# A change to a kernel

A Trainium2 kernel in Tile for eight cores. Each change is traced through the code before it is run; then its result is given, and at the end why.

## The inputs

From the reference program:

~~~python
kernel_name = 'mk_flamingo_gated_d2_seqx_r4_7fe27d'
~~~

The reference program's inputs, by name, type and shape, before any split over the cores:

~~~text
x: bfloat16 [32, 100, 256]
ctx_1024: bfloat16 [32, 361, 256]
g_xattn: bfloat16 [2]
g_ffn: bfloat16 [2]
L0_xattn_Q_weight: bfloat16 [256, 256]
L0_xattn_K_weight: bfloat16 [256, 256]
L0_xattn_V_weight: bfloat16 [256, 256]
L0_xattn_Q_A: bfloat16 [16, 256]
L0_xattn_Q_B: bfloat16 [256, 16]
L0_xattn_K_A: bfloat16 [16, 256]
L0_xattn_K_B: bfloat16 [256, 16]
L0_xattn_V_A: bfloat16 [16, 256]
L0_xattn_V_B: bfloat16 [256, 16]
L0_xattn_O_weight: bfloat16 [256, 256]
L0_ffn_gate_w: bfloat16 [8, 256]
L0_ffn_gate_b: bfloat16 [8]
L0_ffn_w1: bfloat16 [8, 1024, 256]
L0_ffn_b1: bfloat16 [8, 1024]
L0_ffn_w2: bfloat16 [8, 256, 1024]
L0_ffn_b2: bfloat16 [8, 256]
L1_ffn_w1: bfloat16 [1024, 256]
L1_ffn_b1: bfloat16 [1024]
L1_ffn_w2: bfloat16 [256, 1024]
L1_ffn_b2: bfloat16 [256]
L1_ffn_gamma: bfloat16 [256]
L1_ffn_beta: bfloat16 [256]
~~~

## The kernel

This version passes the check below.

~~~python
from contextlib import ExitStack
from concourse import mybir
import concourse.bass as bass
ET = mybir.EngineType
ALU = mybir.AluOpType
AF = mybir.ActivationFunctionType
AX = mybir.AxisListType
BF = mybir.dt.bfloat16
F16 = mybir.dt.float16
F32 = mybir.dt.float32
I32 = mybir.dt.int32
U32 = mybir.dt.uint32
CORES = ("core_a", "core_b", "hbm")
GROUPS = [list(range(8))]
T = 100
NB = 4
NT = T * NB
D = 256
H = 1024
NE = 8
KS = [(0, 128), (128, 128), (256, 105)]
SK = 361
EPS = 1e-5
RND = 1536.0
def input_shard_spec():
    return {
        "x": (CORES, None, None),
        "ctx_1024": (CORES, None, None),
        "L0_ffn_w1": (CORES, None, None),
        "L0_ffn_w2": (CORES, None, None),
        "L1_ffn_w1": (CORES, None),
        "L1_ffn_w2": (None, CORES),
    }
def kernel(tc, ins, outs):
    nc = tc.nc
    V, S, G, PE = nc.vector, nc.scalar, nc.gpsimd, nc.tensor
    with tc.sbuf_pool(name="sb", bufs=1) as sb, tc.sbuf_pool(name="wk", bufs=4) as wk:
        early = ExitStack()
        late = ExitStack()
        ps1 = ExitStack()
        ea = early.enter_context(tc.sbuf_pool(name="ea", bufs=1))
        pT = ps1.enter_context(tc.psum_pool(name="pT", bufs=3))
        pM = ps1.enter_context(tc.psum_pool(name="pM", bufs=3))
        pA = ps1.enter_context(tc.psum_pool(name="pA", bufs=1))
        def tpsum(dt):
            n = 512 if dt == F32 else 1024
            return pT.tile([128, n], dt, name="tp", tag="tp")
        def mpsum():
            return pM.tile([128, 512], F32, name="mm", tag="mm")
        small = pA.tile([128, 512], F32, name="small", tag="small")
        spare = pA.tile([128, 512], F32, name="spare", tag="spare")
        def apsum():
            return spare
        order = ExitStack()
        order.enter_context(tc.manual_schedule(engines={ET.PE, ET.Pool, ET.DVE, ET.Activation}))
        onesb = sb.tile([128, 128], BF, name="onesb")
        V.memset(onesb[:], 1.0)
        idb = sb.tile([128, 128], BF, name="idb")
        G.affine_select(out=idb[:], in_=onesb[:], compare_op=ALU.is_equal, fill=0.0, base=0, pattern=[[1, 128]], channel_multiplier=-1)
        cen = sb.tile([128, 2, D + 1], BF, name="cen")
        V.memset(cen[:, :, 0:D], -1.0 / D)
        V.memset(cen[:, :, D:D + 1], 1.0 / D)
        for k in range(2):
            G.affine_select(out=cen[:, k, k * 128:(k + 1) * 128], in_=cen[:, k, k * 128:(k + 1) * 128], compare_op=ALU.not_equal, fill=1.0 - 1.0 / D, base=0, pattern=[[1, 128]], channel_multiplier=-1)
        negh = sb.tile([128, 4], F32, name="negh")
        V.memset(negh[:], -0.5)
        onesf = sb.tile([128, 128], F32, name="onesf")
        V.memset(onesf[:], 1.0)
        cs = sb.tile([128, 33], F32, name="cs")
        V.memset(cs[:, 0:1], -200.0)
        xs = sb.tile([128, 2, 2 * NT], BF, name="xs")
        yTs = [sb.tile([128, 2, NT], BF, name=f"yT{i}") for i in range(3)]
        b1r = sb.tile([128, H], BF, name="b1r")
        hmT = [sb.tile([128, T], BF, name=f"hmT{i}") for i in range(3)]
        ld = nc.sync.dma_start
        xb = sb.tile([T, NB, D], BF, name="xb")
        w1n = ea.tile([128, 8, D], BF, name="w1n")
        w2n = ea.tile([128, 2, H], BF, name="w2n")
        w1s = ea.tile([128, D], BF, name="w1s")
        w2s = ea.tile([128, 2, 128], BF, name="w2s")
        cb = sb.tile([128, NB, 3, D], BF, name="cb")
        gts = sb.tile([128, 4], BF, name="gts")
        gw = sb.tile([8, D], BF, name="gw")
        gb = sb.tile([128, 8], BF, name="gb")
        b1n = sb.tile([8, H], BF, name="b1n")
        b2n = sb.tile([8, D], BF, name="b2n")
        gaB = sb.tile([128, D], BF, name="gaB")
        beB = sb.tile([128, D], BF, name="beB")
        b2B = sb.tile([128, D], BF, name="b2B")
        wqkvo, lA, lB, lBT = {}, {}, {}, {}
        for n in "QKV":
            lA[n] = ea.tile([128, D], BF, name="lA" + n)
            lBT[n] = ea.tile([128, D], BF, name="lBT" + n)
            V.memset(lA[n][:], 0.0)
            V.memset(lBT[n][:], 0.0)
        for n in "QKV":
            lB[n] = ea.tile([128, 2, 16], BF, name="lB" + n)
        def load_w(n):
            wqkvo[n] = ea.tile([128, 2, D], BF, name="w" + n)
            ld(out=wqkvo[n][:], in_=ins[f"L0_xattn_{n}_weight"].rearrange("(k p) e -> p k e", p=128))
        def load_lw(n):
            ld(out=lB[n][:], in_=ins[f"L0_xattn_{n}_B"].rearrange("(k p) r -> p k r", p=128))
            load_w(n)
            ld(out=lA[n][0:16, :], in_=ins[f"L0_xattn_{n}_A"][:, :])
        load_lw("Q")
        ld(out=xb[:], in_=ins["x"].rearrange("b t d -> t b d"))
        load_lw("K")
        ld(out=w1n[:], in_=ins["L0_ffn_w1"][0].rearrange("(a p) d -> p a d", p=128))
        ld(out=gts[:, 0:2], in_=ins["g_xattn"][:].partition_broadcast(128))
        ld(out=gts[:, 2:4], in_=ins["g_ffn"][:].partition_broadcast(128))
        load_lw("V")
        load_w("O")
        ld(out=w1s[:], in_=ins["L1_ffn_w1"][:, :])
        ld(out=w2s[:], in_=ins["L1_ffn_w2"].rearrange("(k p) h -> p k h", p=128))
        ld(out=gw[:], in_=ins["L0_ffn_gate_w"][:, :])
        ld(out=gb[:], in_=ins["L0_ffn_gate_b"][:].partition_broadcast(128))
        ld(out=w2n[:], in_=ins["L0_ffn_w2"][0].rearrange("(a p) d -> p a d", p=128))
        for t_, n in ((b1n, "L0_ffn_b1"), (b2n, "L0_ffn_b2")):
            ld(out=t_[:], in_=ins[n][:, :])
        V.memset(xs[:, :, NT:2 * NT], 0.0)
        V.memset(b1r[:], 0.0)
        for t_ in hmT:
            V.memset(t_[:], 0.0)
        ld(out=b1r[0:2, :], in_=ins["L1_ffn_b1"][:].partition_broadcast(2))
        for t_, n in ((gaB, "L1_ffn_gamma"), (beB, "L1_ffn_beta"), (b2B, "L1_ffn_b2")):
            ld(out=t_[:], in_=ins[n][:].partition_broadcast(128))
        G.memset(yTs[0][:], 0.0)
        for b in range(2):
            G.dma_start(out=cb[:, b, 0:2], in_=ins["ctx_1024"][b, 0:256].rearrange("(k p) e -> p k e", p=128))
        G.dma_start(out=cb[0:105, :, 2], in_=ins["ctx_1024"][:, 256:361].rearrange("b p e -> p b e"))
        for b in range(2, NB):
            G.dma_start(out=cb[:, b, 0:2], in_=ins["ctx_1024"][b, 0:256].rearrange("(k p) e -> p k e", p=128))
        def warm(n, pool=None):
            ps = (pool or apsum)()
            for _ in range(n):
                PE.matmul(ps[:, 0:128], onesb[:], onesb[:], start=True, stop=True)
        warm(24)
        wsend = ea.tile([128, 4, 1024], BF, name="wsend")
        wall = [sb.tile([128, 8, 1024], BF, name=f"wall{i}") for i in range(4)]
        asend = sb.tile([128, 2], F32, name="asend")
        aall = sb.tile([128, 8, 2], F32, name="aall")
        lsend = ea.tile([128, 512], BF, name="lsend")
        lw = sb.tile([128, 8, 512], BF, name="lw")
        mine = sb.tile([T, NB, D], BF, name="mine")
        coll = ExitStack()
        cc = coll.enter_context(tc.collective(replica_groups=GROUPS, shared_outs=[w[:] for w in wall] + [aall[:], lw[:]], sems=6))
        def send(dst, src, i):
            return cc.remote_dma_broadcast_einops(dst, src, remote_sem=cc.sems[i], repeat="R p f -> S p R f")
        xT = ea.tile([128, 2, NT], BF, name="xT")
        st = sb.tile([T, NB, 6], F32, name="bnst")
        mv0 = sb.tile([T, NB, 2], F32, name="mv0")
        r0 = sb.tile([T, NB], F32, name="r0")
        incs = [None] * 4
        def x_t(k):
            ps = tpsum(BF)
            for b in range(NB):
                PE.transpose(ps[:, b * T:(b + 1) * T], xb[:, b, k * 128:(k + 1) * 128], idb[0:T, 0:T])
            S.copy(xT[:, k], ps[:, 0:NT])
        def w1_part(half, cp):
            ps = tpsum(BF)
            for k in range(2):
                for i in range(4):
                    PE.transpose(ps[:, (k * 4 + i) * 128:(k * 4 + i + 1) * 128], w1n[:, half * 4 + i, k * 128:(k + 1) * 128], idb[:])
            cp(wsend[:, half], ps[:])
        def w2_part(dt_, cp):
            ps = tpsum(BF)
            for ht in range(8):
                PE.transpose(ps[:, ht * 128:(ht + 1) * 128], w2n[:, dt_, ht * 128:(ht + 1) * 128], idb[:])
            cp(wsend[:, 2 + dt_], ps[:])
        def send_w(i):
            incs[i] = send(wall[i][:], wsend[:, i], i)
        wc, lm = {}, {}
        def lora_t(n):
            ps = tpsum(BF)
            for k in range(2):
                PE.transpose(ps[0:16, k * 128:(k + 1) * 128], lB[n][:, k], idb[:])
            S.copy(lBT[n][0:16, :], ps[0:16, 0:256])
        def lora_m(n, add=True):
            lm[n] = mpsum()
            for k in range(2):
                if add:
                    PE.matmul(lm[n][:, k * 256:(k + 1) * 256], idb[:], wqkvo[n][:, k], start=True, stop=False)
                PE.matmul(lm[n][:, k * 256:(k + 1) * 256], lBT[n][:, k * 128:(k + 1) * 128], lA[n][:, :], start=not add, stop=True)
            wc[n] = ea.tile([128, 2, D], BF, name="wc" + n)
        rsB = ea.tile([128, 2, 128], BF, name="rsB")
        def lora_q():
            m = lm["Q"]
            rs = wk.tile([128, 2], F32, name="rs")
            for k in range(2):
                V.scalar_tensor_tensor(out=wc["Q"][:, k], in0=m[:, k * 256:(k + 1) * 256], scalar=1.0, in1=wqkvo["Q"][:, k], op0=ALU.mult, op1=ALU.add, accum_out=rs[:, k:k + 1])
            for k in range(2):
                V.tensor_scalar(rsB[:, k], onesb[:], rs[:, k:k + 1], -1.0 / D, ALU.mult, ALU.mult)
        def lora_kv(n):
            S.copy(wc[n][:].rearrange("p k e -> p (k e)"), lm[n][:])
        def prod(dst, l, r, extra=None):
            m = mpsum()
            for e in range(2):
                for f in range(2):
                    PE.matmul(m[:, e * 256:(e + 1) * 256], l[:, f, e * 128:(e + 1) * 128], r[:, f], start=(f == 0), stop=(f == 1 and extra is None))
                for f in range(2 if extra is not None else 0):
                    PE.matmul(m[:, e * 256:(e + 1) * 256], extra[:, f], r[:, f], start=False, stop=(f == 1))
            return lambda: S.copy(dst[:].rearrange("p k e -> p (k e)"), m[:])
        cT = [ea.tile([128, 2, SK], BF, name=f"cT{b}") for b in range(NB)]
        def ctx_t(b, cp):
            ps = tpsum(BF)
            for e in range(2):
                for kt, (k0, kn) in enumerate(KS):
                    PE.transpose(ps[:, e * 512 + k0:e * 512 + k0 + kn], cb[0:kn, b, kt, e * 128:(e + 1) * 128], idb[0:kn, 0:kn])
            cp(cT[b][:], ps[:].rearrange("p (e k) -> p e k", e=2)[:, :, 0:SK])
        Mw = ea.tile([128, 2, D], BF, name="Mw")
        qm = ea.tile([128, 2, NT], BF, name="qm")
        r16 = sb.tile([T, NB], F32, name="r16")
        r16n = sb.tile([T, NB], F32, name="r16n")
        tg = sb.tile([128, 4], F32, name="tg")
        ss = sb.tile([T, NB], F32, name="ss")
        at = [ea.tile([T, SK], BF, name=f"at{b}") for b in range(NB)]
        sm = {}
        def qm_k(k, cp):
            m = mpsum()
            for e in range(2):
                PE.matmul(m[:, 0:NT], Mw[:, e, k * 128:(k + 1) * 128], xT[:, e], start=(e == 0), stop=(e == 1))
            cp(qm[:, k], m[:, 0:NT])
        def score_mm(b):
            m = sm[b] = mpsum()
            for e in range(2):
                PE.matmul(m[0:T, 0:SK], qm[:, e, b * T:(b + 1) * T], cT[b][:, e], start=(e == 0), stop=(e == 1))
        def score_sm(b):
            m = sm[b]
            mx = wk.tile([T, 1], F32, name="mx")
            V.tensor_reduce(mx[:], m[0:T, 0:SK], AX.X, ALU.max)
            V.tensor_tensor(mx[:], mx[:], r16n[:, b:b + 1], ALU.mult)
            S.activation(at[b][:], m[0:T, 0:SK], AF.Exp, bias=mx[:], scale=r16[:, b:b + 1], accum_out=ss[:, b:b + 1])
        def score(b):
            score_mm(b)
            score_sm(b)
        def norm(b):
            sc = wk.tile([T, 1], F32, name="sc")
            V.reciprocal(sc[:], ss[:, b:b + 1])
            V.tensor_scalar(at[b][:], at[b][:], sc[:], tg[0:T, 0:1], ALU.mult, ALU.mult)
        def split(src, shape, name):
            hl = ea.tile([shape[0], 2] + shape[1:], BF, name=name)
            V.tensor_copy(hl[:, 0], src)
            V.tensor_tensor(hl[:, 1], src, hl[:, 0], ALU.subtract)
            return hl
        def gproj(l, r, name):
            m = mpsum()
            for f in range(2):
                for i in range(2):
                    for d in range(2):
                        PE.matmul(m[:, f * 8:(f + 1) * 8], l[:, d, f * 128:(f + 1) * 128], r[:, i, d], start=(i == 0 and d == 0), stop=(i == 1 and d == 1))
            return split(m[:, 0:16].rearrange("p (f e) -> p f e", f=2), [128, 2, 8], name)
        lora_t("Q")
        warm(5)
        lora_m("Q", add=False)
        lora_t("K")
        warm(3)
        lora_m("K")
        lora_q()
        lora_kv("K")
        x_t(0)
        x_t(1)
        warm(4)
        for b in range(NB):
            V.bn_stats(st[:, b], xb[:, b])
        prod(Mw, wc["Q"], wc["K"], rsB)()
        for b in range(NB):
            V.bn_aggr(mv0[:, b], st[:, b])
        G.tensor_scalar(r16[:], mv0[:, :, 1], float(D), D * EPS, ALU.mult, ALU.add)
        G.tensor_tensor(r16[:], r16[:], negh[0:T, :], ALU.pow)
        ctx_t(0, V.tensor_copy)
        ctx_t(1, V.tensor_copy)
        V.tensor_reduce(asend[:, 0:1], w1s[:], AX.X, ALU.add, apply_absolute_value=True)
        ctx_t(2, S.copy)
        S.activation(tg[:], gts[:], AF.Tanh)
        qm_k(0, S.copy)
        qm_k(1, V.tensor_copy)
        V.tensor_reduce(asend[:, 1:2], w2s[:].rearrange("p a b -> p (a b)"), AX.X, ALU.add, apply_absolute_value=True)
        ctx_t(3, S.copy)
        w1_part(0, V.tensor_copy)
        V.tensor_scalar(r16n[:], r16[:], -1.0, None, ALU.mult)
        lora_t("V")
        ps = tpsum(BF)
        for k in range(2):
            for f in range(2):
                PE.transpose(ps[:, (k * 2 + f) * 128:(k * 2 + f + 1) * 128], wqkvo["O"][:, f, k * 128:(k + 1) * 128], idb[:])
        woT = ea.tile([128, 2, D], BF, name="woT")
        S.copy(woT[:].rearrange("p k e -> p (k e)"), ps[:, 0:512])
        gwc = ea.tile([8, D], F32, name="gwc")
        gws = sb.tile([8, 1], F32, name="gws")
        gwh = ea.tile([8, 2, D], BF, name="gwh")
        gT = ea.tile([128, 2, 2, 8], BF, name="gT")
        score(0)
        score(1)
        V.tensor_reduce(gws[:], gw[:], AX.X, ALU.add)
        score(2)
        score_mm(3)
        lora_m("V")
        lora_kv("V")
        norm(0)
        score_sm(3)
        idh = sb.tile([128, 128], F16, name="idh")
        G.tensor_copy(idh[:], idb[:])
        triu = sb.tile([128, 128], BF, name="triu")
        G.affine_select(out=triu[:], in_=onesb[:], compare_op=ALU.is_gt, fill=0.0, base=0, pattern=[[1, 128]], channel_multiplier=-1)
        iot8 = sb.tile([128, 8], F32, name="iot8")
        G.iota(iot8[:], [[1, 8]], base=0, channel_multiplier=0, allow_small_or_imprecise_dtypes=True)
        iotp = sb.tile([128, NT], BF, name="iotp")
        G.iota(iotp[:], [[1, NT]], base=-200, channel_multiplier=0, allow_small_or_imprecise_dtypes=True)
        hold = sb.tile([1, 8], F32, name="hold")
        G.tensor_scalar(hold[:], gb[0:1, :], 1.0, None, ALU.mult)
        inc_a = send(aall[:], asend[:], 4)
        send_w(0)
        G.tensor_scalar(gws[:], gws[:], -1.0 / D, None, ALU.mult)
        G.tensor_scalar(gwc[:], gw[:], gws[:], 16.0, ALU.add, ALU.mult)
        G.tensor_copy(gwh[:, 0], gwc[:])
        G.tensor_tensor(gwh[:, 1], gwc[:], gwh[:, 0], ALU.subtract)
        x1 = sb.tile([T, NB, D], BF, name="x1")
        xc = sb.tile([T, NB, D + 1], BF, name="xc")
        s1 = sb.tile([T, NB], F32, name="s1")
        q1 = sb.tile([T, NB], F32, name="q1")
        nm1 = sb.tile([T, NB], F32, name="nm1")
        aT, ac, aps, acm = {}, {}, {}, {}
        def attn_t(b):
            ps = aps[b] = tpsum(BF)
            for kt, (k0, kn) in enumerate(KS):
                PE.transpose(ps[0:kn, kt * T:(kt + 1) * T], at[b][:, k0:k0 + kn], idb[0:T, 0:T])
        def attn_a(b):
            ps = aps[b]
            aT[b] = wk.tile([128, 3, T], BF, name="aT")
            V.tensor_copy(aT[b][:, 0:2].rearrange("p a b -> p (a b)"), ps[:, 0:2 * T])
            V.tensor_copy(aT[b][0:105, 2], ps[0:105, 2 * T:3 * T])
        def attn_b(b):
            m = acm[b] = mpsum()
            for e in range(2):
                for kt, (k0, kn) in enumerate(KS):
                    PE.matmul(m[:, e * T:(e + 1) * T], cb[0:kn, b, kt, e * 128:(e + 1) * 128], aT[b][0:kn, kt], start=(kt == 0), stop=(kt == 2))
        def attn_e(b):
            ac[b] = wk.tile([128, 2, T], BF, name="ac_")
            S.copy(ac[b][:].rearrange("p a b -> p (a b)"), acm[b][:, 0:2 * T])
        def att_l(b):
            n = 0
            for l, r in ((xT[:, :, b * T:(b + 1) * T], gT), (ac[b][:], ng)):
                for e in range(2):
                    PE.matmul(small[0:T, b * 16:(b + 1) * 16].rearrange("p (i e) -> p i e", i=2), l[:, e], r[:, :, e], start=(n == 0), stop=(n == 3))
                    n += 1
        Nw = ea.tile([128, 2, D], BF, name="Nw")
        def attn_c(b):
            m = mpsum()
            for e in range(2):
                PE.matmul(m[0:T, 0:D], ac[b][:, e], Nw[:, e], start=(e == 0), stop=(e == 1))
            V.scalar_tensor_tensor(out=x1[:, b], in0=m[0:T, 0:D], scalar=1.0, in1=xb[:, b], op0=ALU.mult, op1=ALU.add, accum_out=s1[:, b:b + 1])
            V.tensor_scalar(nm1[:, b:b + 1], s1[:, b:b + 1], -1.0 / D, None, ALU.mult)
        def attn_q(b):
            jk = wk.tile([T, D], BF, name="jk", bufs=2)
            S.activation(jk[:], x1[:, b], AF.Square, bias=nm1[:, b:b + 1], accum_out=q1[:, b:b + 1])
        mab = sb.tile([128, 2], F32, name="mab")
        sw = sb.tile([128, 2], F32, name="sw")
        qk = sb.tile([128, 2], F32, name="qk")
        asum = sb.tile([128, 2], F32, name="asum")
        qw = ea.tile([128, 2, D], BF, name="qw")
        def l1_a():
            cc.wait_inc(cc.sems[4], inc_a, acquire=[aall[:]])
            V.tensor_reduce(asum[:], aall[:].rearrange("p r c -> p c r"), AX.X, ALU.add)
            PE.matmul(small[:, 64:66], onesf[:], asum[:], start=True, stop=True)
        def l1_b1():
            V.tensor_scalar(mab[:], small[:, 64:66], 1.0 / (H * D), EPS, ALU.mult, ALU.max)
            V.reciprocal(sw[:], mab[:])
            V.tensor_scalar(qk[:], mab[:], tg[:, 3:4], None, ALU.mult)
        def l1_b2():
            V.tensor_scalar(qw[:, 0], w1s[:], sw[:, 0:1], 192.0, ALU.mult, ALU.add)
            V.tensor_scalar(qw[:, 1], w2s[:].rearrange("p a b -> p (a b)"), sw[:, 1:2], 192.0, ALU.mult, ALU.add)
            V.tensor_scalar(qw[:], qw[:], 191.0, 193.0, ALU.max, ALU.min)
        def l1_c():
            ps = pY.tile([128, 1024], BF, name="my", tag="my")
            for i in range(4):
                PE.transpose(ps[:, i * 128:(i + 1) * 128], qw[:, i // 2, (i % 2) * 128:(i % 2 + 1) * 128], idb[:])
            V.tensor_scalar(lsend[:], ps[:, 0:512], 192.0, None, ALU.subtract)
        psw = tpsum(BF)
        for k in range(2):
            for i in range(4):
                PE.transpose(psw[:, (k * 4 + i) * 128:(k * 4 + i + 1) * 128], w1n[:, 4 + i, k * 128:(k + 1) * 128], idb[:])
        attn_t(0)
        nw_e = prod(Nw, wc["V"], woT)
        attn_a(0)
        norm(1)
        attn_b(0)
        S.copy(wsend[:, 1, 0:512], psw[:, 0:512])
        norm(2)
        V.tensor_copy(wsend[:, 1, 512:1024], psw[:, 512:1024])
        send_w(1)
        nw_e()
        attn_e(0)
        attn_t(1)
        attn_a(1)
        norm(3)
        attn_c(0)
        attn_b(1)
        attn_t(2)
        attn_e(1)
        attn_a(2)
        attn_q(0)
        attn_c(1)
        attn_b(2)
        attn_e(2)
        attn_t(3)
        attn_a(3)
        ps = tpsum(BF)
        for i in range(2):
            for k in range(2):
                PE.transpose(ps[:, (i * 2 + k) * 8:(i * 2 + k + 1) * 8], gwh[:, i, k * 128:(k + 1) * 128], idb[0:8, 0:8])
        V.tensor_copy(gT[:].rearrange("p i k e -> p (i k e)"), ps[:, 0:32])
        attn_q(1)
        attn_c(2)
        attn_b(3)
        attn_e(3)
        uT = gproj(wqkvo["O"], gT, "uT")
        attn_q(2)
        attn_c(3)
        attn_q(3)
        ng = gproj(wc["V"], uT, "ng")
        l1_a()
        w2_part(0, V.tensor_copy)
        send_w(2)
        for b in range(NB):
            att_l(b)
        l1_b1()
        r1 = sb.tile([T, NB], F32, name="r1")
        lg = sb.tile([T, NB, 8], F32, name="lg")
        lg4 = small[0:T, 0:64].rearrange("p (b i e) -> p b i e", b=NB, i=2)
        m8 = sb.tile([T, NB, 8], F32, name="m8")
        i8 = sb.tile([T, NB, 8], U32, name="i8")
        tg1 = sb.tile([128, 1], F32, name="tg1")
        Gm = sb.tile([128, NB, 2, D], BF, name="Gm")
        def gate_a(lo, hi):
            G.tensor_scalar(r1[:, lo:hi], q1[:, lo:hi], D * EPS, None, ALU.add)
            G.tensor_tensor(r1[:, lo:hi], r1[:, lo:hi], negh[0:T, lo:hi], ALU.pow)
            V.tensor_copy(lg[:, lo:hi], lg4[:, lo:hi, 1])
            V.tensor_tensor(lg[:, lo:hi], lg[:, lo:hi], lg4[:, lo:hi, 0], ALU.add)
        def gate_b(lo, hi):
            V.tensor_tensor(lg[:, lo:hi], lg[:, lo:hi], r1[:, lo:hi].unsqueeze(2).to_broadcast([T, hi - lo, 8]), ALU.mult)
            V.tensor_tensor(lg[:, lo:hi], lg[:, lo:hi], gb[0:T].unsqueeze(1).to_broadcast([T, hi - lo, 8]), ALU.add)
            for b in range(lo, hi):
                V.max(out=m8[:, b], in_=lg[:, b])
            for b in range(lo, hi):
                V.max_index(out=i8[:, b], in_max=m8[:, b], in_values=lg[:, b])
        gm = {}
        def gmat(b):
            m = gm[b] = mpsum()
            for d in range(2):
                for kt, (k0, kn) in enumerate(KS):
                    PE.matmul(m[:, d * 256:(d + 1) * 256], cb[0:kn, b, kt, d * 128:(d + 1) * 128], cb[0:kn, b, kt], start=(kt == 0), stop=(kt == 2))
        def gmat_e(b):
            S.activation(Gm[:, b].rearrange("p a b -> p (a b)"), gm[b][:], AF.Copy, scale=tg1[:])
        V.tensor_scalar(tg1[:], tg[:, 1:2], 16.0 / T, None, ALU.mult)
        G.tensor_scalar(xc[:, :, D], nm1[:], -1.0, None, ALU.mult)
        gate_a(0, 3)
        gate_a(3, 4)
        gate_b(0, 3)
        def xc_(b):
            S.activation(xc[:, b, 0:D], x1[:, b], AF.Identity, bias=nm1[:, b:b + 1])
        gmat(0)
        gmat_e(0)
        xc_(0)
        gmat(1)
        gmat_e(1)
        xc_(1)
        psw = tpsum(BF)
        for ht in range(8):
            PE.transpose(psw[:, ht * 128:(ht + 1) * 128], w2n[:, 1, ht * 128:(ht + 1) * 128], idb[:])
        gmat(2)
        b1T = sb.tile([128, 10, 8], F32, name="b1T")
        psb = tpsum(BF)
        for h in range(10):
            src = b1n[:, h * 128:(h + 1) * 128] if h < 8 else b2n[:, (h - 8) * 128:(h - 7) * 128]
            PE.transpose(psb[:, h * 8:(h + 1) * 8], src, idb[0:8, 0:8])
        gate_b(3, 4)
        ex = sb.tile([T, NB, 8], F32, name="ex")
        i2 = sb.tile([T, NB, 2], F32, name="i2")
        es = sb.tile([T, NB], F32, name="es")
        w_ = sb.tile([T, NB], F32, name="w_")
        p1 = sb.tile([T, NB], F32, name="p1")
        oh = sb.tile([T, NE, NB], BF, name="oh")
        t1 = sb.tile([T, NE, NB], F32, name="t1")
        reg = sb.tile([1, 16], I32, name="reg")
        nn = sb.tile([1, 8], F32, name="nn")
        pos = sb.tile([T, NB], F32, name="pos")
        V.tensor_tensor(ex[:], m8[:], m8[:, :, 0:1].to_broadcast([T, NB, 8]), ALU.subtract)
        V.tensor_copy(i2[:], i8[:, :, 0:2])
        V.scalar_tensor_tensor(out=es[:], in0=ex[:, :, 1], scalar=-87.3, in1=i2[:, :, 1], op0=ALU.is_gt, op1=ALU.mult)
        V.tensor_tensor(es[:], es[:], i2[:, :, 0], ALU.max)
        V.tensor_tensor(oh[:], es[:].unsqueeze(1).to_broadcast([T, NE, NB]), iot8[0:T].unsqueeze(2).to_broadcast([T, NE, NB]), ALU.is_equal)
        S.activation(ex[:], ex[:], AF.Exp)
        pc = small[:, 128:192]
        PE.matmul(pc[:, 0:32], onesb[0:T, :], oh[:].rearrange("p e b -> p (e b)"), start=True, stop=True)
        PE.matmul(pc[0:T, 32:64], triu[0:T, 0:T], oh[:].rearrange("p e b -> p (e b)"), start=True, stop=True)
        S.copy(wsend[:, 3], psw[:])
        send_w(3)
        gmat(3)
        xc_(2)
        xc_(3)
        S.copy(b1T[:].rearrange("p k e -> p (k e)"), psb[:, 0:80])
        gmat_e(2)
        gd = sb.tile([1, 2], F32, name="gd")
        S.activation(gd[:], onesf[0:1, 0:2], AF.Gelu)
        gmat_e(3)
        V.tensor_tensor(w_[:], es[:], i2[:, :, 0], ALU.is_equal)
        V.tensor_tensor_scan(cs[:, 1:33], onesf[:, 0:32], pc[:, 0:32], -200.0, ALU.mult, ALU.add)
        c4 = cs[0:1, 0:32].rearrange("p (e b) -> p e b", b=NB)[:, :, 0]
        c4n = cs[0:1, 1:33].rearrange("p (e b) -> p e b", b=NB)[:, :, 3]
        V.tensor_tensor(t1[:].rearrange("p e b -> p (e b)"), pc[0:T, 32:64], cs[0:T, 0:32], ALU.add)
        V.tensor_tensor(nn[:], c4n, c4, ALU.subtract)
        V.tensor_tensor(t1[:], t1[:], oh[:], ALU.mult)
        V.tensor_reduce(p1[:], ex[:], AX.X, ALU.add)
        V.tensor_scalar(reg[:, 0:8], nn[:], 1.0, None, ALU.max)
        V.reciprocal(p1[:], p1[:])
        V.tensor_tensor(w_[:], w_[:], ex[:, :, 1], ALU.max)
        V.tensor_reduce(pos[:], t1[:].rearrange("p e b -> p b e"), AX.X, ALU.add)
        V.scalar_tensor_tensor(out=p1[:], in0=p1[:], scalar=16.0, in1=r1[:], op0=ALU.mult, op1=ALU.mult)
        V.tensor_scalar(reg[:, 8:16], c4, 200.0, None, ALU.add)
        V.tensor_tensor(w_[:], w_[:], p1[:], ALU.mult)
        Pw = ea.tile([T, NB, NT], BF, name="Pw")
        Pm = sb.tile([T, NB, NT], BF, name="Pm")
        for b in range(NB):
            V.tensor_scalar(Pw[:, b], iotp[0:T], pos[:, b:b + 1], w_[:, b:b + 1], ALU.is_equal, ALU.mult)
        _, nreg = nc.values_load_multi_w_load_instructions(reg[0:1, 0:8], engines=(ET.PE, ET.Activation, ET.DVE), min_val=1, max_val=NT, skip_runtime_bounds_check_because="token counts of one core, clamped to at least 1")
        _, oreg = nc.values_load_multi_w_load_instructions(reg[0:1, 8:16], engines=(ET.DVE, ET.Pool), min_val=0, max_val=NT, skip_runtime_bounds_check_because="a prefix sum of token counts of one core")
        shr = {}
        def shapes(e):
            for nm, eng in (("pe", PE), ("act", S), ("dve", V)):
                h = eng.shape_register(e)
                eng.move_shape([h], [[(1, nreg[e])]])
                shr[nm, e] = h
        m = [mpsum(), mpsum()]
        for b in range(NB):
            for k in range(2):
                PE.matmul(m[k][:, 0:NT], xc[:, b, k * 128:(k + 1) * 128], Pw[:, b], start=(b == 0), stop=(b == 3))
        V.tensor_copy(xs[:, 0, 0:NT], m[0][:, 0:NT])
        S.copy(xs[:, 1, 0:NT], m[1][:, 0:NT])
        shapes(0)
        shapes(1)
        for i in range(4):
            cc.wait_inc(cc.sems[i], incs[i], acquire=[wall[i][:]])
        ps1.close()
        ps2 = ExitStack()
        pH = ps2.enter_context(tc.psum_pool(name="pH", bufs=5))
        pY = ps2.enter_context(tc.psum_pool(name="pY", bufs=2))
        pW = ps2.enter_context(tc.psum_pool(name="pW", bufs=1))
        for t_ in yTs[1:]:
            G.memset(t_[:], 0.0)
        for b in range(2):
            G.tensor_scalar(Pm[:, b], iotp[0:T], pos[:, b:b + 1], None, ALU.is_equal)
        b2t = sb.tile([T, D], F32, name="b2t")
        PT = sb.tile([T, NB, NT], BF, name="PT")
        yc = sb.tile([128, 2, 2 * NT], BF, name="yc")
        xe, hT, my = {}, {}, {}
        def dispatch(e):
            if not e:
                xe[e] = xs
                return
            xe[e] = wk.tile([128, 2, NT], BF, name="xe", tag="xe")
            V.tensor_copy(xe[e][:], xs[:, :, bass.ds(oreg[e], NT)])
        wm = pW.tile([128, 512], F32, name="wm", tag="wm")
        def wpsum():
            return wm
        def up_down(e, downs, aside={}):
            pieces = [(d, half, i) for d in downs for half in range(2) for i in range(4)]
            if e < NE:
                hT[e] = wk.tile([128, 8, NT], BF, name="hT", tag="hT", bufs=3)
            for ht in range(8):
                half, i = divmod(ht, 4)
                if e < NE:
                    m = pH.tile([128, 512], F32, name="mh", tag="mh")
                    for k in range(2):
                        PE.matmul(m[:, 0:NT].shape_from_register(shr["pe", e]), wall[half][:, e, (k * 4 + i) * 128:(k * 4 + i + 1) * 128],
                                  xe[e][:, k, 0:NT].shape_from_register(shr["pe", e]), start=(k == 0), stop=(k == 1))
                    if ht in (1, 4, 6):
                        V.tensor_scalar(hT[e][:, ht].shape_from_register(shr["dve", e]), m[:, 0:NT].shape_from_register(shr["dve", e]), b1T[:, ht, e:e + 1], 0.0, ALU.add, ALU.max)
                    else:
                        S.activation(hT[e][:, ht].shape_from_register(shr["act", e]), m[:, 0:NT].shape_from_register(shr["act", e]), AF.Relu, bias=b1T[:, ht, e:e + 1])
                if ht in aside:
                    aside[ht]()
                if e < 4:
                    warm(2 if e < 2 else 1, wpsum)
                for d, half, i in pieces[ht * len(pieces) // 8:(ht + 1) * len(pieces) // 8]:
                    yT = yTs[d % 3]
                    if not i:
                        my[d] = pY.tile([128, 512], F32, name="my", tag="my")
                    for h_ in (2 * i, 2 * i + 1):
                        PE.matmul(my[d][:, 0:NT].shape_from_register(shr["pe", d]), wall[2 + half][:, d, h_ * 128:(h_ + 1) * 128],
                                  hT[d][:, h_].shape_from_register(shr["pe", d]), start=(h_ == 0), stop=(h_ == 7))
                    if i < 3:
                        continue
                    if half:
                        V.tensor_scalar(yT[:, 1].shape_from_register(shr["dve", d]), my[d][:, 0:NT].shape_from_register(shr["dve", d]), b1T[:, 9, d:d + 1], None, ALU.add)
                    else:
                        S.activation(yT[:, 0].shape_from_register(shr["act", d]), my[d][:, 0:NT].shape_from_register(shr["act", d]), AF.Identity, bias=b1T[:, 8, d:d + 1])
                    if d == NE - 2 and half:
                        V.tensor_copy(yc[:, :, bass.ds(oreg[d], NT)], yT[:])
                    elif d == NE - 1:
                        V.tensor_copy(yc[:, half, bass.ds(oreg[d], NT)], yT[:, half])
                    elif half and d < NE - 2:
                        G.tensor_copy(yc[:, :, bass.ds(oreg[d], NT)], yT[:])
        def perm_t(p):
            ps = pH.tile([128, 1024], BF, name="mh", tag="mh")
            for b in range(NB):
                PE.transpose(ps[0:T, b * T:(b + 1) * T], Pm[:, b, p * T:(p + 1) * T], idb[0:T, 0:T])
            V.tensor_copy(PT[:, p], ps[0:T, 0:NT])
        dispatch(0)
        dispatch(1)
        def pm(b):
            V.tensor_scalar(Pm[:, b], iotp[0:T], pos[:, b:b + 1], None, ALU.is_equal)
        for e in range(NE):
            aside = {}
            if e + 2 < NE:
                aside[2] = lambda e=e: dispatch(e + 2)
            if e == 2:
                aside[4] = lambda: pm(2)
                aside[6] = lambda: pm(3)
            elif 3 <= e < 3 + NB:
                aside[5] = lambda e=e: perm_t(e - 3)
            up_down(e, [[], [], [0], [1, 2]][e] if e < 4 else [e - 1], aside)
            if e < 2:
                (l1_c if e else l1_b2)()
                inc_l = send(lw[:], lsend[:], 5) if e else None
            if e + 2 < NE:
                shapes(e + 2)
        up_down(NE, [NE - 1])
        warm(12, wpsum)
        G.tensor_scalar(gaB[:], gaB[:], -16.0 / D, None, ALU.mult)
        G.tensor_scalar(b2t[:], b2B[0:T], tg[0:T, 3:4], None, ALU.mult)
        cc.wait_inc(cc.sems[5], inc_l, acquire=[lw[:]])
        coll.close()
        ps2.close()
        early.close()
        la = late.enter_context(tc.sbuf_pool(name="la", bufs=1, reuse_waits="tile"))
        every = [la.tile([T, 8, D], BF, name=f"every{b}") for b in range(NB)]
        cc = coll.enter_context(tc.collective(replica_groups=GROUPS, shared_outs=[e[:] for e in every], sems=4))
        pT = late.enter_context(tc.psum_pool(name="pT3", bufs=3))
        pM = late.enter_context(tc.psum_pool(name="pM3", bufs=2))
        pU = late.enter_context(tc.psum_pool(name="pU3", bufs=2))
        pW = late.enter_context(tc.psum_pool(name="pW3", bufs=1))
        wm = pW.tile([128, 512], F32, name="wm3", tag="wm3")
        ysb = la.tile([T, NB, D + 1], BF, name="ysb")
        for p in range(NB):
            ps = mpsum() if p == 3 else tpsum(F32)
            for k in range(2):
                PE.matmul(ps[0:T, 0:D + 1], yc[:, k, p * T:(p + 1) * T], cen[:, k], start=(k == 0), stop=(k == 1))
            if p % 2:
                V.tensor_scalar(ysb[:, p], ps[0:T, 0:D + 1], tg[0:T, 2:3], None, ALU.mult)
            else:
                S.activation(ysb[:, p], ps[0:T, 0:D + 1], AF.Copy, scale=tg[0:T, 2:3])
        warm(4, wpsum)
        x2 = la.tile([T, NB, D], BF, name="x2")
        x3 = la.tile([T, NB, D], F32, name="x3")
        x3b = la.tile([T, NB, D], F32, name="x3b")
        stt = {n: sb.tile([T, NB], F32, name=n) for n in ("m2", "q2_", "r2", "s3", "q3", "r3")}
        def col(n, b):
            return stt[n][:, b:b + 1]
        def rstd(r, q, b, scale=1.0):
            G.tensor_scalar(col(r, b), col(q, b), scale, D * EPS, ALU.mult, ALU.add)
            G.tensor_tensor(col(r, b), col(r, b), negh[0:T, 0:1], ALU.pow)
        def chain(b):
            t = {}
            def x2_mm():
                t["x2m"] = mpsum()
                PE.matmul(t["x2m"][0:T, 0:D + 1], idb[0:T, 0:T], xc[:, b], start=True, stop=False)
                for p in range(NB):
                    PE.matmul(t["x2m"][0:T, 0:D + 1], PT[:, p, b * T:(b + 1) * T], ysb[:, p], start=False, stop=(p == 3))
            def x2_ev():
                S.copy(x2[:, b], t["x2m"][0:T, 0:D])
            def x2_m():
                V.tensor_copy(col("m2", b), t["x2m"][0:T, D:D + 1])
            def x2_tr():
                t["p"] = tpsum(BF)
                for k in range(2):
                    PE.transpose(t["p"][:, k * T:(k + 1) * T], x2[:, b, k * 128:(k + 1) * 128], idb[0:T, 0:T])
            def x2_sq():
                jk = wk.tile([T, D], BF, name="jk", bufs=2)
                S.activation(jk[:], x2[:, b], AF.Square, accum_out=col("q2_", b))
            def x2_cp():
                t["x2T"] = la.tile([128, 2, T], BF, name="x2T", bufs=3)
                S.copy(t["x2T"][:].rearrange("p k t -> p (k t)"), t["p"][:, 0:2 * T])
            def x2_rs():
                rstd("r2", "q2_", b)
            def x3_mm():
                t["m"] = mpsum()
                for k in range(2):
                    PE.matmul(t["m"][0:T, 0:D], t["x2T"][:, k], Gm[:, b, k], start=(k == 0), stop=(k == 1))
            def x3_res():
                V.scalar_tensor_tensor(out=x3[:, b], in0=t["m"][0:T, 0:D], scalar=col("r2", b), in1=x2[:, b], op0=ALU.mult, op1=ALU.add, accum_out=col("s3", b))
            def x3_sq():
                jk = wk.tile([T, D], BF, name="jk", bufs=2)
                S.activation(jk[:], x3[:, b], AF.Square, bias=col("s3", b), scale=-float(D), accum_out=col("q3", b))
            def x3_c():
                t["h"] = la.tile([T, D], F32, name="h", bufs=3)
                S.activation(t["h"][:], x3[:, b], AF.Identity, bias=col("s3", b), scale=-float(D))
            def x3_h():
                G.tensor_tensor(t["h"][:], t["h"][:], gaB[0:T], ALU.mult)
            def x3_rs():
                rstd("r3", "q3", b, D ** -2.0)
            def ln1():
                t["am"] = wk.tile([T, 4], F32, name="am")
                V.scalar_tensor_tensor(out=t["h"][:], in0=t["h"][:], scalar=col("r3", b), in1=beB[0:T], op0=ALU.mult, op1=ALU.add)
            def ln2():
                V.tensor_reduce(t["am"][:, 0:1], t["h"][:], AX.X, ALU.max, apply_absolute_value=True)
            def ln3():
                am = t["am"]
                V.tensor_scalar(am[:, 0:1], am[:, 0:1], EPS, 1.0 / 127, ALU.max, ALU.mult)
                V.reciprocal(am[:, 1:2], am[:, 0:1])
            def ln4():
                t["q"] = la.tile([T, D], F16, name="q", bufs=3)
                V.tensor_scalar(t["q"][:], t["h"][:], t["am"][:, 1:2], RND, ALU.mult, ALU.add)
            def hm():
                am = t["am"]
                t["hm"] = wk.tile([T, 2], BF, name="hm")
                G.tensor_tensor(am[:, 3:4], am[:, 1:2], sw[0:T, 0:1], ALU.mult)
                G.tensor_scalar(t["hm"][:, 0:1], am[:, 3:4], 1.0, None, ALU.mult)
                G.tensor_tensor(t["hm"][:, 1:2], am[:, 3:4], t["hm"][:, 0:1], ALU.subtract)
                G.tensor_tensor(am[:, 2:3], am[:, 0:1], mab[0:T, 0:1], ALU.mult)
            def q_tr():
                t["p"] = tpsum(F16)
                for k in range(2):
                    PE.transpose(t["p"][:, k * T:(k + 1) * T], t["q"][:, k * 128:(k + 1) * 128], idh[0:T, 0:T])
            def hm_tr():
                t["p2"] = tpsum(BF)
                PE.transpose(t["p2"][0:2, 0:T], t["hm"][:], idb[0:T, 0:T])
            def q_cp():
                t["qT"] = la.tile([128, 2, T], BF, name="qT", bufs=3)
                V.tensor_scalar(t["qT"][:].rearrange("p a b -> p (a b)"), t["p"][:, 0:2 * T], RND, None, ALU.subtract)
            def hm_cp():
                S.copy(hmT[b % 3][0:2, :], t["p2"][0:2, 0:T])
            def up0():
                t["m"] = [pU.tile([128, 512], F32, name="up", tag="up") for _ in range(2)]
                for hf, m in enumerate(t["m"]):
                    for k in range(2):
                        PE.matmul(m[0:T, :], t["qT"][:, k], lw[:, hf * 4:(hf + 1) * 4, k * 128:(k + 1) * 128], start=(k == 0), stop=False)
            def up1():
                for hf, m in enumerate(t["m"]):
                    PE.matmul(m[0:T, :], hmT[b % 3][:], b1r[:, hf * 512:(hf + 1) * 512], start=False, stop=True)
                t["g"] = la.tile([T, H], BF, name="g", bufs=3)
            def gelu(hf):
                def f():
                    S.activation(t["g"][:, hf * 512:(hf + 1) * 512], t["m"][hf][0:T, :], AF.Gelu, scale=t["am"][:, 2:3])
                return f
            parts = 2
            w = H // parts
            def g_max(i):
                def f():
                    if not i:
                        t["bm"] = wk.tile([T, 4], F32, name="bm")
                    V.tensor_reduce(t["bm"][:, i:i + 1], t["g"][:, i * w:(i + 1) * w], AX.X, ALU.max, apply_absolute_value=True)
                return f
            def x3_m():
                S.activation(x3b[:, b], x3[:, b], AF.Identity, bias=col("m2", b))
            def x3_a():
                G.tensor_tensor(x3b[:, b], x3b[:, b], b2t[:], ALU.add)
            def x3_b():
                V.scalar_tensor_tensor(out=x3b[:, b], in0=x3[:, b], scalar=col("m2", b), in1=b2t[:], op0=ALU.add, op1=ALU.add)
            def g_sc():
                bm = t["bm"]
                V.tensor_tensor(bm[:, 0:1], bm[:, 0:1], bm[:, 1:2], ALU.max)
                V.tensor_scalar(bm[:, 0:1], bm[:, 0:1], EPS, 1.0 / 127, ALU.max, ALU.mult)
                V.reciprocal(bm[:, 2:3], bm[:, 0:1])
                t["q2"] = la.tile([T, H], F16, name="q2", bufs=3)
                t["g2T"] = la.tile([128, 8, T], BF, name="g2T", bufs=3)
            def bq():
                bm = t["bm"]
                G.tensor_tensor(bm[:, 3:4], bm[:, 0:1], qk[0:T, 1:2], ALU.mult)
            def g_q(i):
                def f():
                    V.tensor_scalar(t["q2"][:, i * w:(i + 1) * w], t["g"][:, i * w:(i + 1) * w], t["bm"][:, 2:3], RND, ALU.mult, ALU.add)
                return f
            def hs(i):
                return range(i * 8 // parts, (i + 1) * 8 // parts)
            def g_tr(i):
                def f():
                    t["p", i] = tpsum(F16)
                    for j, h_ in enumerate(hs(i)):
                        PE.transpose(t["p", i][:, j * T:(j + 1) * T], t["q2"][:, h_ * 128:(h_ + 1) * 128], idh[0:T, 0:T])
                return f
            def g_cp(i):
                def f():
                    S.activation(t["g2T"][:, hs(i)[0]:hs(i)[-1] + 1].rearrange("p a b -> p (a b)"), t["p", i][:, 0:len(hs(i)) * T], AF.Copy, bias=-RND)
                return f
            def down(i):
                def f():
                    if not i:
                        t["m"] = mpsum()
                    for h_ in hs(i):
                        PE.matmul(t["m"][0:T, 0:D], t["g2T"][:, h_], lw[:, h_, 256:512], start=(h_ == 0), stop=(h_ == 7))
                return f
            def out():
                V.scalar_tensor_tensor(out=mine[:, b], in0=t["m"][0:T, 0:D], scalar=t["bm"][:, 3:4], in1=x3b[:, b], op0=ALU.mult, op1=ALU.add)
            def give():
                inc = send(every[b][:], mine[:, b], b)
                cc.wait_inc(cc.sems[b], inc, acquire=[every[b][:]])
                ld(out=outs[0].rearrange("(r b) t d -> b t r d", b=NB)[b], in_=every[b][:])
            return {
                "x2_mm": x2_mm, "x2_m": x2_m, "x2_ev": x2_ev, "x2_tr": x2_tr, "x2_sq": x2_sq, "x2_rs": x2_rs, "x2_cp": x2_cp,
                "x3_mm": x3_mm, "x3_res": x3_res, "x3_c": x3_c, "x3_sq": x3_sq, "x3_h": x3_h, "x3_rs": x3_rs, "ln1": ln1, "ln2": ln2,
                "ln3": ln3, "hm": hm, "ln4": ln4, "q_tr": q_tr, "hm_tr": hm_tr, "q_cp": q_cp, "up0": up0, "hm_cp": hm_cp, "x3_m": x3_m,
                "up1": up1, "gelu0": gelu(0), "gelu1": gelu(1), "max0": g_max(0), "max1": g_max(1), "g_sc": g_sc, "q0": g_q(0),
                "bq": bq, "tr0": g_tr(0), "q1": g_q(1), "tr1": g_tr(1), "cp0": g_cp(0), "x3_a": x3_a, "cp1": g_cp(1), "down0": down(0),
                "down1": down(1), "out": out, "give": give,
            }
        steps = [chain(b) for b in range(NB)]
        for name in """
            x2_mm.0 x2_m.0 x2_mm.1 x2_ev.0 x2_tr.0 x2_sq.0 x2_rs.0 x2_ev.1 x2_cp.0 x2_mm.2 x2_sq.1 x2_tr.1 x2_m.1 x2_m.2 x2_ev.2 x2_rs.1
            x2_sq.2 x3_mm.0 w.3 x2_tr.2 x3_res.0 x2_rs.2 x2_cp.1 x2_cp.2 x3_c.0 w.4 x3_mm.1 x3_sq.0 x3_h.0 x3_mm.2 x3_res.1 x3_sq.1 x3_res.2
            w.5 x2_mm.3 x3_rs.0 ln1.0 ln2.0 x3_c.1 ln3.0 x2_ev.3 x3_rs.1 x2_sq.3 x2_m.3 w.6 x2_tr.3 x3_h.1 hm.0 x2_cp.3 w.6 x3_mm.3 ln4.0
            x3_sq.2 w.1 q_tr.0 ln1.1 w.2 hm_tr.0 q_cp.0 x3_rs.2 x3_c.2 ln2.1 up0.0 hm_cp.0 x3_h.2 x3_m.2 ln3.1 up1.0 ln4.1 gelu0.0 q_tr.1
            ln1.2 x2_rs.3 ln2.2 gelu1.0 x3_res.3 hm.1 q_cp.1 w.9 hm_tr.1 x3_c.3 x3_h.3 x3_sq.3 hm_cp.1 w.1 up0.1 max0.0 x3_rs.3 ln3.2 up1.1
            max1.0 x3_m.0 ln4.2 q_tr.2 g_sc.0 gelu0.1 hm.2 gelu1.1 ln1.3 q0.0 q_cp.2 ln2.3 w.8 hm_tr.2 max0.1 ln3.3 bq.0 tr0.0 hm_cp.2 up0.2
            x3_m.1 q1.0 hm.3 up1.2 tr1.0 ln4.3 q_tr.3 cp0.0 gelu0.2 max1.1 x3_a.0 g_sc.1 hm_tr.3 q_cp.3 cp1.0 down0.0 down1.0 max0.2 gelu1.2
            q0.1 max1.2 up0.3 hm_cp.3 out.0 g_sc.2 up1.3 q1.1 give.0 tr0.1 gelu0.3 bq.1 q0.2 max0.3 w.3 tr1.1 bq.2 tr0.2 cp0.1 gelu1.3 x3_a.1
            q1.2 max1.3 down0.1 cp0.2 cp1.1 x3_m.3 tr1.2 x3_a.3 g_sc.3 down0.2 cp1.2 q0.3 down1.1 w.1 tr0.3 q1.3 tr1.3 down1.2 cp0.3 out.1
            down0.3 bq.3 cp1.3 x3_a.2 out.2 down1.3 out.3 give.1 give.3 give.2
        """.split():
            n, b = name.split(".")
            if n == "w":
                warm(int(b), wpsum)
            else:
                steps[int(b)][n]()
        coll.close()
        order.close()
        late.close()
~~~

## The check

Each version is built for the chip and then run in the instruction-level simulator with its race detector on. The run must end, and the outputs must be finite and agree with the reference within bounds. A version can fail by a data race, a semaphore race, a deadlock, NaN or inf, wrong values, a read of memory that it has not written, or a refusal by the build. The simulator fills memory that was never written with NaN and refuses most reads of bytes that still belong to an earlier tile. Tile gives a tile its slot at its first write; tiles of one tag take their slots in the order in which the code first writes them, while other ready work may be reordered; a deadlock over slots is found when the kernel is built.

## Change 1, to the kernel above

~~~diff
--- before.py
+++ after.py
@@ -393,37 +393,41 @@
         attn_t(1)
         attn_a(1)
         norm(3)
+        warm(3)
         attn_c(0)
         attn_b(1)
         attn_t(2)
         attn_e(1)
         attn_a(2)
         attn_q(0)
-        attn_c(1)
-        attn_b(2)
-        attn_e(2)
-        attn_t(3)
-        attn_a(3)
         ps = tpsum(BF)
         for i in range(2):
             for k in range(2):
                 PE.transpose(ps[:, (i * 2 + k) * 8:(i * 2 + k + 1) * 8], gwh[:, i, k * 128:(k + 1) * 128], idb[0:8, 0:8])
         V.tensor_copy(gT[:].rearrange("p i k e -> p (i k e)"), ps[:, 0:32])
+        warm(4)
+        attn_c(1)
+        attn_b(2)
+        attn_e(2)
+        attn_t(3)
+        uT = gproj(wqkvo["O"], gT, "uT")
+        attn_a(3)
         attn_q(1)
+        warm(4)
         attn_c(2)
         attn_b(3)
         attn_e(3)
-        uT = gproj(wqkvo["O"], gT, "uT")
+        ng = gproj(wc["V"], uT, "ng")
         attn_q(2)
+        warm(4)
+        for b in range(NB - 1):
+            att_l(b)
         attn_c(3)
+        att_l(3)
         attn_q(3)
-        ng = gproj(wc["V"], uT, "ng")
-        l1_a()
         w2_part(0, V.tensor_copy)
         send_w(2)
-        for b in range(NB):
-            att_l(b)
-        l1_b1()
+        l1_a()
         r1 = sb.tile([T, NB], F32, name="r1")
         lg = sb.tile([T, NB, 8], F32, name="lg")
         lg4 = small[0:T, 0:64].rearrange("p (b i e) -> p b i e", b=NB, i=2)
@@ -522,6 +526,7 @@
         Pm = sb.tile([T, NB, NT], BF, name="Pm")
         for b in range(NB):
             V.tensor_scalar(Pw[:, b], iotp[0:T], pos[:, b:b + 1], w_[:, b:b + 1], ALU.is_equal, ALU.mult)
+        l1_b1()
         _, nreg = nc.values_load_multi_w_load_instructions(reg[0:1, 0:8], engines=(ET.PE, ET.Activation, ET.DVE), min_val=1, max_val=NT, skip_runtime_bounds_check_because="token counts of one core, clamped to at least 1")
         _, oreg = nc.values_load_multi_w_load_instructions(reg[0:1, 8:16], engines=(ET.DVE, ET.Pool), min_val=0, max_val=NT, skip_runtime_bounds_check_because="a prefix sum of token counts of one core")
         shr = {}
~~~

### Trace

1. Hunks in order.
 - `warm(3)` and three `warm(4)` calls: matmuls into `spare`, columns 0:128.
 - The `gwh` transposes and the `gT` copy move ahead of `attn_c(1)`; tag `tp`.
 - `uT = gproj(...)` moves between `attn_t(3)` and `attn_a(3)`; tag `mm`.
 - `ng = gproj(...)` moves before `attn_q(2)`; `att_l(0..2)` go before `attn_c(3)` and `att_l(3)` after it; bank of `small`.
 - `l1_a()` moves behind `send_w(2)` and all `att_l`; semaphore 4, `aall`, `small[:, 64:66]`.
 - `l1_b1()` moves to after the `Pw` loop; reads `small[:, 64:66]`, writes `mab`, `sw`, `qk`.

2. Warm matmuls. `ps = (pool or apsum)()` gives `spare`, a live tile of `pA` until `ps1.close()`. Each is `start=True, stop=True` on `onesb`, written at the top. It is a tile apart from `small`, with a bank of its own, so it stays clear of every group in `small`; only TensorE writes that bank and nothing reads it.

3. Is `gwh` written before the earlier transposes? `G.tensor_copy(gwh[:, 0], gwc[:])` and the subtract into `gwh[:, 1]` stand before `attn_t(0)`. Their chain is `gws` (a VectorE reduce after `score(1)`), then Pool. Ahead of them on Pool are `inc_a = send(...)` and `send_w(0)`, whose sources come from the `asend` reductions and `w1_part(0, ...)`, all earlier. No Pool item there needs a moved TensorE instruction, so no cycle arises.

4. Slots of `tp`, 3 of them, in first-write order: psw, t0, t1, t2, gwh, t3, w2_part. t1 needs psw read: the two `wsend[:, 1]` copies stand before `attn_t(1)`. The gwh tile needs t1's slot holder two back, t0, read by `attn_a(0)`; more exactly psw→t1? Counting again with three slots: psw, t0, t1 fill them, for t2 it is enough that psw is read, for gwh that t0 is, for t3 t1, for w2_part t2. The readers `attn_a(0)`, `attn_a(1)` and `attn_a(2)` all precede those writes in the code.

5. Slots of `mm`, also 3: Nw, b0, c0, b1, c1, b2, uT, c2, b3, ng, c3. b1 needs Nw (`nw_e()`, earlier); c1 needs b0 (`attn_e(0)`); b2 needs c0 (the `scalar_tensor_tensor` in `attn_c(0)`); uT needs b1 (`attn_e(1)`); c2 needs c1; b3 needs b2 (`attn_e(2)`); ng needs uT (its `split`); c3 needs c2. Every reader is earlier in code order, and the four engines are kept in that order by `manual_schedule`.

6. Does putting `uT` before `attn_a(3)` block VectorE? Its `split` waits for the uT matmuls, which follow `attn_t(3)` on TensorE and need `gT`, copied earlier on VectorE, and `wqkvo["O"]`, loaded. That ends.

7. Names: `ng` is a closure name in `att_l`. It is now assigned before the first `att_l` call, and `uT` before `ng`. `wc["V"]` was written by `lora_kv("V")`. `ac[0..2]` exist after `attn_e(2)`, `ac[3]` after `attn_e(3)`, which precedes `ng`; tag `ac_` has 4 slots for 4 tiles.

8. Accumulation bits in `small`. Each `att_l(b)` runs four matmuls with start at n=0 and stop at n=3, contiguous on TensorE; `attn_c(3)` between groups writes another bank. The Trainium skill's PSUM page states that the first matmul clears written-bits over the bank and leaves data alone. `l1_a` then starts on columns 64:66 when all four groups are closed, so `lg4` data in 0:64 survives.

9. Does `small[:, 64:66]` survive until the later `l1_b1`? The writes in between are `pc[:, 0:32]` and `pc[0:T, 32:64]`, columns 128:192, single-matmul groups. Column 64:66 data is kept. Tile tracks the bank accesses of VectorE and TensorE, so the reads are ordered against those writes; `ps1.close()` comes after.

10. Consumers of `mab`, `sw`, `qk`: `l1_b2` at e=0, `hm`, `bq`. All are behind the new place. `tg` is long written. Between `Pw` and the register loads, `l1_b1` touches neither `reg` nor its engines' registers.

11. Wait on semaphore 4: `cc.wait_inc(cc.sems[4], inc_a, acquire=[aall[:]])` is met by the send before `send_w(0)` on every core. Now `send_w(2)` precedes the wait, and `send_w(3)` still follows. Index 4 has one send and one wait, so no other increment can meet it.

12. Weighing: no fault was reached. The riskiest new access is the late read of `small[:, 64:66]` after the `pc` matmuls; it closes with `pc = small[:, 128:192]`, disjoint columns with data untouched by the clear. The forecast is a pass.

Verdict before the run: it passes the check (chance of passing: 90 in 100).

### Result

The version passed the check.

## Why change 1 passed

A near version deadlocked:

~~~text
concourse.bass_interp.DeadlockException: Deadlock detected!
Core 0, ins I-863, BassTilePoolBoundary (release boundary of pool pA) from kernel.py::547 deadlocked waiting for instruction I-936, InstTensorScalarPtr from kernel.py::366 to complete in instruction I-863
Core 0, ins I-863, BassTilePoolBoundary (release boundary of pool pA) from kernel.py::547 deadlocked waiting for instruction I-1987, BassTileRelease from test.py::541 to start in instruction I-863
Core 0, ins I-869, BassTilePoolBoundary (alloc boundary of pool pY) from kernel.py::550 deadlocked waiting for instruction I-863, BassTilePoolBoundary (release boundary of pool pA) from kernel.py::547 to complete in instruction I-869
[cut]
~~~

From that version to this one:

~~~diff
--- before.py
+++ after.py
@@ -527,4 +527,5 @@
         for b in range(NB):
             V.tensor_scalar(Pw[:, b], iotp[0:T], pos[:, b:b + 1], w_[:, b:b + 1], ALU.is_equal, ALU.mult)
+        l1_b1()
         _, nreg = nc.values_load_multi_w_load_instructions(reg[0:1, 0:8], engines=(ET.PE, ET.Activation, ET.DVE), min_val=1, max_val=NT, skip_runtime_bounds_check_because="token counts of one core, clamped to at least 1")
         _, oreg = nc.values_load_multi_w_load_instructions(reg[0:1, 8:16], engines=(ET.DVE, ET.Pool), min_val=0, max_val=NT, skip_runtime_bounds_check_because="a prefix sum of token counts of one core")
@@ -625,6 +626,4 @@
             up_down(e, [[], [], [0], [1, 2]][e] if e < 4 else [e - 1], aside)
             if e < 2:
-                if not e:
-                    l1_b1()
                 (l1_c if e else l1_b2)()
                 inc_l = send(lw[:], lsend[:], 5) if e else None
~~~

The place most easily broken is the deadline on reading `small`. It belongs to `pA`, opened under `ps1`, whose pools take 3 + 3 + 2 = 8 PSUM banks. After `ps1.close()` the pools `pH`, `pY` and `pW` take 5 + 2 + 1 = 8 again, so they need the old banks back. The change delays `l1_b1()`, whose `V.tensor_scalar(mab[:], small[:, 64:66], ...)` reads `small`, but puts it right after the `Pw` loop, before `ps1.close()`.

The near version called it at `e == 0` after `up_down`, behind the close. Its message says the release boundary of `pA` waits for I-936, an InstTensorScalarPtr from line 366, which counted back from the hunk header at line 393 is that `mab` read, and that `pY`'s alloc boundary waits for the release. VectorE follows code order under `manual_schedule`, so the read stood behind `up_down(0)` work, which uses `pH` and, through `warm(2, wpsum)`, `pW`; of the new pools the printed lines show `pY` blocked, and the rest is cut. The rule comes from code and message: where an engine's order is fixed, the last read of a pool's tile must precede, in that order, work that needs the pool's successor on the same banks.

Until then columns 64:66 survive: `pc = small[:, 128:192]` is disjoint, and the skill's PSUM page says that a starting matmul clears bits, not data. Semaphore 4's wait is only a declaration holding the later read of `aall`.

On a chip. No chip run of this version is shown, and a pass in the simulator leaves that open.

The trace in hindsight. The deciding fact is in step 9, "`ps1.close()` comes after", said in half a line. Step 12 then names the disjoint columns as what closes the riskiest access; that line is true, but the near version's deadlock shows the pool's close to be the tighter limit.

Step 4's "t1 needs psw read" is false: with three slots psw, t0 and t1 take one each; its "two back" for the gwh tile is off by one too, as t0 stands three places back. The step corrects itself. The `mm` order in step 5 recounts as 11 tiles with every reader three places back earlier in code.

The pass settles, at the build, the slot orders of steps 4 to 6 and, for the simulator, the bank sharing in steps 8 and 9. No step rested on left-out lines.

To carry over. When a read of a PSUM tile is moved later, find the close of its pool and check that the read stands before it in the engine's fixed order, ahead of any work on pools that take over those banks.
